# A change to a kernel

A Trainium2 kernel in raw Bass. Each change is traced through the code before it is run; then its result is given, and at the end why.

## The inputs

The reference program's inputs, by name, type and shape:

~~~text
x: float32 [50000, 64]
src: int32 [25000]
dst: int32 [25000]
edge_attr_16: float32 [25000, 16]
edge_attr_3: float32 [25000, 3]
edge_type_8: int32 [25000]
node_type_2: int32 [50000]
L0_gnn_W: float32 [4, 16, 64]
L0_gnn_W_edge: float32 [4, 16, 16]
L0_gnn_a: float32 [4, 48]
L0_gnn_ln_scale: float32 [64]
L0_gnn_ln_bias: float32 [64]
L1_gnn_We1: float32 [129, 64]
L1_gnn_be1: float32 [64]
L1_gnn_We2: float32 [64, 64]
L1_gnn_be2: float32 [64]
L1_gnn_Wa: float32 [64, 1]
L1_gnn_ba: float32 [1]
L1_gnn_Wn1: float32 [128, 64]
L1_gnn_bn1: float32 [64]
L1_gnn_Wn2: float32 [64, 64]
L1_gnn_bn2: float32 [64]
L2_gnn_W_self: float32 [64, 64]
L2_gnn_W_groups: float32 [2, 64, 64]
L3_gnn_W_self: float32 [64, 64]
L3_gnn_b_self: float32 [64]
L3_gnn_W: float32 [8, 64, 64]
L3_gnn_att_src: float32 [8, 64]
L3_gnn_att_dst: float32 [8, 64]
L3_gnn_bias: float32 [8, 64]
~~~

## The kernel

This version passes the check below. Parts that the changes do not touch are left out, as marked.

~~~python
from contextlib import ExitStack
import concourse.bass as bass
from concourse import mybir
F32 = mybir.dt.float32
BF16 = mybir.dt.bfloat16
I32 = mybir.dt.int32
ALU = mybir.AluOpType
ACT = mybir.ActivationFunctionType
AX = mybir.AxisListType
N = 50000
E = 25000
D = 64
P = 125
EJ = E // P
# ... lines 15 to 19 left out
R = 8
H = 4
HF = 16
LO = 256
HB = 98
# ... lines 25 to 28 left out
assert P * EJ == E and P * NK == N and 2 * HB * LO >= N and CH % 2 == 0 and NCH % 2 == 0
class Count:
    def __init__(self, sem):
        self.sem, self.n = sem, 0
    def up(self, ins):
        self.n += 1
        return ins.then_inc(self.sem, 1)
# ... lines 36 to 38 left out
    def __init__(self, sem, per, base=0, g=None):
        self.sem, self.per, self.base, self.n, self.g = sem, per, base, 0, g
    def up(self, ins):
        self.n += 1
        assert self.n <= self.per
        return ins.then_inc(self.sem, 1)
# ... lines 45 to 50 left out
class Graph:
    def __init__(self, nc, args, ctx):
        self.nc, self.ctx, self.a = nc, ctx, args
        self.sems, self.raised = {"waits_passed": ctx.enter_context(nc.semaphore("waits_passed"))}, []
    def sem(self, name):
        if name not in self.sems:
            self.sems[name] = self.ctx.enter_context(self.nc.semaphore(name))
        self.raised.append(self.sems[name])
        return self.sems[name]
    def once(self, name):
        return self.ctx.enter_context(self.nc.semaphore(name))
    def passed(self, eng):
        eng.sem_inc(self.sems["waits_passed"], 1)
# ... lines 64 to 71 left out
    def sb(self, name, shape, dt=F32, ctx=None):
        t = (ctx or self.ctx).enter_context(self.nc.sbuf_tensor(name, shape, dt))
        return t
    def ps(self, name, shape, dt=F32, ctx=None):
        return ctx.enter_context(self.nc.psum_tensor(name, shape, dt))
def weights(g):
    g.ident = g.sb("ident", [128, 128])
    g.identb = g.sb("identb", [128, 128], BF16)
# ... lines 80 to 100 left out
def load_and_constants(g):
# ... lines 102 to 105 left out
    with ExitStack() as ctx:
        sb = lambda n, s, d=F32: g.sb(n, s, d, ctx)
# ... lines 108 to 117 left out
        hl = sb("hl", [P, 4, EJ], I32); iot = sb("iot", [P, LO], I32)
        shift = sb("shift", [D, 128])
        ps = g.ps("prep_ps", [128, 512], F32, ctx)
        ps2 = g.ps("prep_ps2", [128, 512], F32, ctx)
        ps3 = g.ps("prep_ps3", [128, 512], F32, ctx)
        L = [0]
        PREP = 9
        with nc.Block() as block:
            @block.sync
            def _(sp):
# ... lines 128 to 144 left out
                for b, n in enumerate(("L0_gnn_ln_scale", "L0_gnn_ln_bias")):
                    load(g.lnw[:, b, :], row(a[n]).broadcast_to([P, D]))
                load(g.w1a[:, :], a["L1_gnn_We1"][0:2 * D, :])
                load(g.w1r[:, :], a["L1_gnn_We1"][2 * D:2 * D + 1, :].broadcast_to([P, D]))
# ... lines 149 to 152 left out
                load(g.ba[:, :], row(a["L1_gnn_ba"]).broadcast_to([D, 1]))
# ... lines 154 to 163 left out
                load(att3[0:D, :], a["L3_gnn_att_src"].rearrange("r f -> (r f)").rearrange("(a n) -> a n", a=1).broadcast_to([D, R * D]))
                load(att3[D:128, :], a["L3_gnn_att_dst"].rearrange("r f -> (r f)").rearrange("(a n) -> a n", a=1).broadcast_to([D, R * D]))
# ... lines 166 to 168 left out
            def _(pool):
# ... lines 170 to 173 left out
                pool_n.up(pool.iota(iot[:, :], pattern=[[1, LO]], base=0, channel_multiplier=0))
# ... lines 175 to 186 left out
            def _(v):
                def up(ins):
                    v_n.up(ins)
                v.wait_ge(pc, PREP)
                v.wait_ge(ld, L[0])
                up(v.tensor_copy(g.identb[:, :], g.ident[:, :]))
# ... lines 193 to 195 left out
                up(v.tensor_tensor(wea[:, :, :], we[:, :].unsqueeze(1).broadcast_to([D, H, HF]),
                                   abd[:, 2, :].unsqueeze(2).broadcast_to([D, H, HF]), ALU.mult))
                up(v.tensor_copy(g.wa[:, :], wacol[:, 0:1].broadcast_to([D, D])))
# ... lines 199 to 210 left out
                for s, idx in enumerate((di, si)):
                    up(v.tensor_scalar(hl[:, 2 * s, :], idx[:, :], 8, None, ALU.logical_shift_right))
                    up(v.tensor_scalar(hl[:, 2 * s + 1, :], idx[:, :], LO - 1, None, ALU.bitwise_and))
                up(v.memset(g.keys[:, :, EJ:], 0.0))
                up(v.tensor_copy(g.iota[:, :], iot[:, :]))
                up(v.tensor_copy(g.iotaf[:, :], iot[0:P, 0:R]))
                v_n.here(v)
                up(v.tensor_copy(g.keys[:, :, 0:EJ], hl[:, :, :]))
                v.wait_ge(tc, 3)
                up(v.tensor_copy(g.w0[0:D, 0:D], ps[0:D, 0:D]))
                up(v.tensor_scalar(g.w0[D:128, 0:D], ps[D:128, 0:D], -1.0, None, ALU.mult))
# ... lines 222 to 226 left out
                up(v.tensor_copy(g.n1[0:D, :], ps[0:D, 0:D]))
# ... lines 228 to 232 left out
                for h in range(H):
                    up(v.tensor_tensor(tmp[:, :, :], ea[:, :, :],
                                       wvb[:, h, :].unsqueeze(1).broadcast_to([P, EJ, 16]), ALU.mult))
# ... lines 236 to 240 left out
                up(v.tensor_tensor(g.n3[0:D, :], ps[0:D, 0:D], g.ident[0:D, 0:D], ALU.add))
# ... lines 242 to 250 left out
                up(v.tensor_copy(g.b4[:, :].rearrange("p (k d) -> p k d", k=NG),
                                 bsum[:, :].unsqueeze(1).broadcast_to([1, NG, D])))
# ... lines 253 to 255 left out
            def _(t):
# ... lines 257 to 259 left out
                t_n.up(t.transpose(ps[:, 0:D], wd[:, :, :].rearrange("p b i -> p (b i)"), g.ident[0:D, 0:D]))
# ... lines 261 to 266 left out
                t_n.up(t.transpose(ps[0:D, 0:D], ws2[:, :], g.ident[0:D, 0:D]))
                t_n.up(t.matmul(ps3[:, 0:R], shift[:, :], u3[0:D, 0:R], start=True, stop=True))
def histogram(g):
    sem = g.sem
    onehot, used, filled, zeroed = sem("hist_onehot"), sem("hist_used"), sem("hist_filled"), sem("hist_zeros")
    vc, tc = sem("base_vector"), sem("base_tensor")
    with ExitStack() as ctx:
        hi = [g.sb(f"h_hi{b}", [P, 2, 2 * HB], BF16, ctx) for b in range(2)]
        lo = [g.sb(f"h_lo{b}", [P, 2, LO], BF16, ctx) for b in range(2)]
        zero = g.sb("h_zero", [P, 512], BF16, ctx)
        incl = g.sb("incl", [HB, 2, 2, LO], F32, ctx)
        total = g.sb("row_total", [HB, 2, 2], F32, ctx)
        prev = g.sb("row_prev", [HB, 2, 2], F32, ctx)
        before = g.sb("before", [HB, HB], F32, ctx)
        cnt = [g.ps(f"count{s}", [HB, 512], F32, ctx) for s in range(2)]
        rows = g.ps("rows", [HB, 4], F32, ctx)
        with g.nc.Block() as block:
            @block.vector
            def _(v):
                v.memset(zero[:, :], 0.0).then_inc(zeroed, 1)
                v.sem_inc(used, 2)
                with v.Fori(0, EJ // 2) as i:
                    for b in range(2):
                        j = i * 2 + b
                        v.wait_ge(used, j + 1)
                        for s in range(2):
                            v.tensor_scalar(hi[b][:, s, :], g.iota[:, 0:2 * HB],
                                            g.keys[:, 2 * s, bass.ds(j, 1)], None, ALU.is_equal)
                            last = v.tensor_scalar(lo[b][:, s, :], g.iota[:, :],
                                                   g.keys[:, 2 * s + 1, bass.ds(j, 1)], None, ALU.is_equal)
                        last.then_inc(onehot, 1)
                n = Count(vc)
                n.up(v.memset(prev[:, :, :], 0.0))
                v.wait_ge(filled, 1)
                n.here(v)
                for s in range(2):
                    for h in range(2):
                        n.up(v.tensor_tensor_scan(incl[:, s, h, :], g.ones[0:HB, 0:1].broadcast_to([HB, LO]),
                                                  cnt[s][:, h * LO:(h + 1) * LO], 0.0, ALU.mult, ALU.add))
                n.here(v)
                n.up(v.tensor_copy(total[:, :, :], incl[:, :, :, LO - 1]))
                n.here(v)
                n.up(v.tensor_copy(prev[:, :, 1], total[:, :, 0]))
                v.wait_ge(tc, 1)
                for s in range(2):
                    n.up(v.tensor_tensor(g.base[:, s, :], incl[:, s, :, :].rearrange("p h l -> p (h l)"),
                                         cnt[s][:, :], ALU.subtract))
                n.here(v)
                for s in range(2):
                    for h in range(2):
                        k = 2 * s + h
                        n.up(v.tensor_scalar(g.base[:, s, h * LO:(h + 1) * LO],
                                             g.base[:, s, h * LO:(h + 1) * LO], rows[:, k:k + 1], None, ALU.add))
            @block.gpsimd
            def _(pool):
                n = Count(g.sem("before_mask"))
                n.up(pool.memset(before[:, :], 1.0))
                n.here(pool)
                n.up(pool.affine_select(out=before[:, :], in_=before[:, :], compare_op=ALU.is_gt, fill=0.0,
                                        base=0, pattern=[[1, HB]], channel_multiplier=-1))
                g.before_sem = n.sem
                n.up(pool.memset(g.strict[:, :], 1.0))
                n.here(pool)
                n.up(pool.affine_select(out=g.strict[:, :], in_=g.strict[:, :], compare_op=ALU.is_gt, fill=0.0,
                                        base=0, pattern=[[1, P]], channel_multiplier=-1))
            @block.tensor
            def _(t):
                t.wait_ge(zeroed, 1)
                for s in range(2):
                    t.matmul(cnt[s][:, :], zero[:, 0:HB], zero[:, :], start=True, stop=False,
                             skip_group_check=True)
                with t.Fori(0, EJ // 2) as i:
                    for b in range(2):
                        t.wait_ge(onehot, i * 2 + b + 1)
                        for s in range(2):
                            for h in range(2):
                                last = t.matmul(cnt[s][:, h * LO:(h + 1) * LO], hi[b][:, s, h * HB:(h + 1) * HB],
                                                lo[b][:, s, :], start=False, stop=False, skip_group_check=True)
                        last.then_inc(used, 1)
                for s in range(2):
                    last = t.matmul(cnt[s][:, :], zero[:, 0:HB], zero[:, :], start=False, stop=True,
                                    skip_group_check=True)
                last.then_inc(filled, 1)
                t.wait_ge(g.before_sem, 2)
                t.wait_ge(vc, 7)
                t.matmul(rows[:, :], before[:, :], total[:, :, :].rearrange("p s h -> p (s h)"),
                         start=True, stop=False)
                t.matmul(rows[:, :], g.ones[0:HB, 0:HB], prev[:, :, :].rearrange("p s h -> p (s h)"),
# ... lines 355 to 385 stand in the diff
        with g.nc.Block() as block:
            @block.vector
            def _(v):
# ... lines 389 to 472 stand in the diff
                            for k in range(RC):
                                pool.indirect_dma_start(
                                    out=g.sorted[s][:, :],
                                    out_offset=bass.IndirectOffsetOnAxis(ap=pidx[b][:, s, k:k + 1], axis=0),
                                    in_=stage[b][:, k, :], in_offset=None,
                                    bounds_check=E - 1, oob_is_err=False).then_inc(sent[b], 16)
                for b in range(2):
                    pool.wait_ge(sent[b], EJ * 16)
            @block.sync
            def _(sp):
                sp.wait_ge(zeroed, 2)
                with sp.Fori(0, NK // 16) as i:
                    for b in range(2):
                        k = i * 16 + 8 * b
                        sp.wait_ge(x_out[b], i * 16)
                        sp.dma_start(cp[b][:, :, 0, :], xin[:, bass.ds(k, 8), :]).then_inc(x_in[b], 16)
                    for b in range(2):
                        k = i * 16 + 8 * b
                        sp.wait_ge(x_in[b], i * 16 + 16)
                        sp.dma_start(t0[:, bass.ds(k, 8), :, :], cp[b][:, :, :, :]).then_inc(x_out[b], 16)
                for b in range(2):
                    sp.wait_ge(x_out[b], NK // 16 * 16)
def read_orders(g):
    ld, pc, vc = g.sem("orders_loaded"), g.sem("orders_pool"), g.sem("orders_vector")
    with ExitStack() as ctx:
        nxt = [g.sb(f"next{s}", [P, 1], F32, ctx) for s in range(2)]
        prv = [g.sb(f"prev{s}", [P, 1], F32, ctx) for s in range(2)]
        rec = [g.sb(f"sorted_rec{s}", [P, EJ, REC], F32, ctx) for s in range(2)]
        same = g.sb("same_next", [P, EJ], F32, ctx)
        rowf = g.sb("rowf", [P, EJ], F32, ctx)
        with g.nc.Block() as block:
            @block.gpsimd
            def _(pool):
                for s in range(2):
                    pool.memset(nxt[s][:, :], -1.0).then_inc(pc, 1)
                    pool.memset(prv[s][:, :], -1.0).then_inc(pc, 1)
            @block.sync
            def _(sp):
                sp.wait_ge(pc, 4)
                for s, f in ((0, DST), (1, SRC)):
                    flat = g.sorted[s].rearrange("(p j) r -> p j r", p=P)
                    sp.dma_start(rec[s][:, :, :], flat).then_inc(ld, 16)
                    sp.dma_start(prv[s][1:P, :], flat[0:P - 1, EJ - 1, f:f + 1],
                                 allow_slow_non_contiguous=True).then_inc(ld, 16)
                    sp.dma_start(nxt[s][0:P - 1, :], flat[1:P, 0, f:f + 1],
                                 allow_slow_non_contiguous=True).then_inc(ld, 16)
            @block.vector
            def _(v):
                n = Count(vc)
                v.wait_ge(ld, 96)
                for s, f in ((0, DST), (1, SRC)):
                    key = rec[s][:, :, f]
                    for k, e in ((0, SRC), (1, DST)):
                        n.up(v.tensor_copy(g.row1[s][:, k, :], rec[s][:, :, e]))
                        n.up(v.tensor_scalar(g.row2[s][:, k, :], rec[s][:, :, e], 2.0, None, ALU.mult))
                    n.up(v.tensor_tensor(g.cont[s][:, 1:], key[:, 1:], key[:, 0:EJ - 1], ALU.is_equal))
                    n.up(v.tensor_tensor(g.cont[s][:, 0:1], key[:, 0:1], prv[s][:, :], ALU.is_equal))
                    n.here(v)
                    n.up(v.tensor_tensor(same[:, 0:EJ - 1], key[:, 0:EJ - 1], key[:, 1:], ALU.is_equal))
                    n.up(v.tensor_tensor(same[:, EJ - 1:], key[:, EJ - 1:], nxt[s][:, :], ALU.is_equal))
                    n.up(v.tensor_scalar(rowf[:, :], key, 2.0, 1.0, ALU.mult, ALU.add))
                    n.here(v)
                    n.up(v.scalar_tensor_tensor(rowf[:, :], same[:, :], SKIP, rowf[:, :], ALU.mult, ALU.add))
                    if s == 0:
                        n.up(v.tensor_copy(g.goes_on[:, :], same[:, :]))
                    n.here(v)
                    n.up(v.tensor_copy(g.out_row[s][:, :], rowf[:, :]))
                    n.up(v.tensor_tensor_scan(g.open[s][:, :], g.cont[s][:, :], g.ones[0:P, 0:1].broadcast_to([P, EJ]),
                                              1.0, ALU.mult, ALU.mult))
                    n.here(v)
                n.up(v.tensor_copy(g.etype[:, :], rec[0][:, :, TYPE]))
                n.up(v.tensor_copy(g.radial[:, :], rec[1][:, :, RADIAL]))
                n.up(v.tensor_copy(g.attn[:, :, :], rec[0][:, :, ATT:ATT + H].rearrange("p j h -> p h j")))
                n.here(v)
def gather(pool, g, name, rows, table, i, b, c, idx, dst, free, ready, n, sides, width=D):
    pool.wait_ge(free, c + 1)
    g.passed(pool)
    for k in range(sides):
        n.up(pool.tensor_copy(idx[:, k, :], rows[:, k, bass.ds(c * G, G)]))
    n.here(pool, i)
    for t in range(G):
        for k in range(sides):
            pool.indirect_dma_start(out=dst[:, t, k * width:(k + 1) * width], out_offset=None, in_=table,
                                    in_offset=bass.IndirectOffsetOnAxis(ap=idx[:, k, t:t + 1], axis=0),
                                    bounds_check=2 * N - 1 if table is not g.x_rows else N - 1,
                                    oob_is_err=False).then_inc(ready[b], 16)
def edges(g, layer):
    sem = lambda n: g.sem(f"{n}_e")
    row_free, row_ready, copied = sem("rows_free"), [g.once(f"rows_ready{b}_e{layer}") for b in range(2)], sem("idx_copied")
    turned, turned_out, turned_free = sem("turned"), sem("turned_out"), sem("turned_free")
# ... lines 563 to 565 left out
    with ExitStack() as ctx:
        sb = lambda n, s, d=F32: g.sb(f"{n}_e{layer}", s, d, ctx)
        ps = lambda n, s, d=F32: g.ps(f"{n}_e{layer}", s, d, ctx)
# ... lines 569 to 571 left out
        tp = [ps(f"tp{b}", [128, G * P]) for b in range(2)]
        src_rows = (g.row1 if layer == 0 else g.row2)[order]
        table = {0: g.x_rows, 1: g.tab[1], 3: g.tab[3]}.get(layer)
        if layer == 0:
            W = D + 2 * H
            out = [ps(f"out{b}", [P, G, W]) for b in range(2)]
        if layer == 1:
            out = [ps(f"out{b}", [P, G, D]) for b in range(2)]
            h_ps = [ps(f"h{k}", [D, G * P]) for k in range(3)]
# ... lines 581 to 584 left out
        if layer == 2:
            lrow = [sb(f"lrow{b}", [P, G, g.LW]) for b in range(2)]
            pick = sb("pick", [P, 2, G])
            out = [ps(f"out{b}", [P, G, D]) for b in range(2)]
            masked, picked = sem("masked"), sem("picked")
        if layer == 3:
            hr = [ps(f"hr{b}", [P, R * D]) for b in range(2)]
            sc = [ps(f"sc{b}", [P, G, 2 * R]) for b in range(2)]
# ... lines 593 to 596 left out
        with g.nc.Block() as block:
            @block.gpsimd
            def _(pool):
                n = LoopCount(copied, 2 * sides, g=g)
                with pool.Fori(0, CH // 2) as i:
# ... lines 602 to 607 left out
            def _(t):
                if layer != 2:
                    t.sem_inc(row_free, 2)
                t.sem_inc(turned_free, 2)
                with t.Fori(0, CH // 2) as i:
                    for b in range(2):
                        c = i * 2 + b
                        if layer == 2:
                            t.wait_ge(masked, c + 1)
                        else:
                            t.wait_ge(row_ready[b], i * (32 * G) + 32 * G)
                        for k in range(G):
                            last = t.transpose(tp[b][:, k * P:(k + 1) * P], rows[b][:, k, :], g.ident[0:P, 0:P])
                        last.then_inc(turned, 1)
                        if layer != 2:
                            t.wait_ge(turned, c + 1)
                            t.sem_inc(row_free, 1)
                        t.wait_ge(turned_out, c + 1)
                        if layer == 0:
                            t.wait_ge(made_free, c + 1)
                            for k in range(G):
                                last = t.matmul(out[b][:, k, :], xt[b][:, k * P:(k + 1) * P], g.w0[:, :],
                                                start=True, stop=True)
                            last.then_inc(made, 1)
                            t.wait_ge(made, c + 1)
                            t.sem_inc(turned_free, 1)
                        if layer == 1:
# ... lines 635 to 639 left out
                            t.sem_inc(turned_free, 1)
# ... lines 641 to 648 left out
                            for k in range(G):
                                last = t.transpose(out[b][:, k, :], msg[:, k * P:(k + 1) * P], g.ident[0:D, 0:D])
                            last.then_inc(made, 1)
                        if layer == 2:
                            t.wait_ge(made_free, c + 1)
                            for k in range(G):
                                last = t.matmul(out[b][:, k, :], xt[b][:, k * P:(k + 1) * P], g.wg[:, :],
                                                start=True, stop=True)
                            last.then_inc(made, 1)
                            t.wait_ge(made, c + 1)
                            t.sem_inc(turned_free, 1)
                        if layer == 3:
                            t.wait_ge(made_free, c + 1)
                            for k in range(G):
                                last = t.matmul(sc[b][:, k, :], xt[b][:, k * P:(k + 1) * P], g.w3s[:, :],
                                                start=True, stop=True)
                            last.then_inc(made, 1)
# ... lines 666 to 670 left out
                            t.sem_inc(turned_free, 1)
            @block.scalar
            def _(a):
                with a.Fori(0, CH // 2) as i:
                    for b in range(2):
                        c = i * 2 + b
                        a.wait_ge(turned, c + 1)
                        a.wait_ge(turned_free, c + 1)
                        a.activation(xt[b][:, :], tp[b][:, :], ACT.Copy).then_inc(turned_out, 1)
# ... lines 680 to 687 left out
            def _(v):
                v.sem_inc(made_free, 2)
                if layer == 2:
                    v.sem_inc(row_free, 2)
                if layer == 3:
                    v.sem_inc(hr_free, 2)
# ... lines 694 to 696 left out
                with v.Fori(0, CH // 2) as i:
                    for b in range(2):
                        c = i * 2 + b
                        at = bass.ds(c * G, G)
                        if layer == 1:
                            v.tensor_tensor(diag[b][:, :, :], g.ident[0:P, 0:P].unsqueeze(1).broadcast_to([P, G, P]),
                                            g.radial[:, at].unsqueeze(2).broadcast_to([P, G, P]), ALU.mult
# ... lines 704 to 707 left out
                        if layer == 2:
                            v.wait_ge(row_ready[b], i * (16 * G) + 16 * G)
                            v.wait_ge(turned, c)
                            for k in range(2):
                                n.up(v.tensor_scalar(pick[:, k, :], lrow[b][:, :, D], float(k), None, ALU.is_equal))
                            n.here(v, i)
                            for k in range(2):
                                last = v.tensor_tensor(rows[b][:, :, k * D:(k + 1) * D], lrow[b][:, :, 0:D],
                                                       pick[:, k, :].unsqueeze(2).broadcast_to([P, G, D]), ALU.mult)
                            last.then_inc(masked, 1)
                            v.wait_ge(masked, c + 1)
                            v.sem_inc(row_free, 1)
# ... lines 720 to 726 left out
                        if layer == 3:
                            n.up(v.tensor_tensor(pick[b][:, :, :], g.iotaf[:, 0:R].unsqueeze(1).broadcast_to([P, G, R]),
                                                 g.etype[:, at].unsqueeze(2).broadcast_to([P, G, R]), ALU.is_equal))
                            n.here(v, i)
                            for k in range(2):
                                last = v.tensor_tensor(psc[:, k, :, :], sc[b][:, :, k * R:(k + 1) * R],
                                                       pick[b][:, :, :], ALU.mult)
                            n.up(last)
                            n.here(v, i)
                            v.sem_inc(made_free, 1)
                            n.up(v.tensor_reduce(g.score[:, 0:2, at], psc[:, :, :, :], AX.X, ALU.add))
                            for k in range(G):
                                v.wait_ge(hr_ready, c * G + k + 1)
                                n.up(v.tensor_tensor(prod[k % 2][:, :].rearrange("p (r f) -> p r f", r=R),
                                                     hr[k % 2][:, :].rearrange("p (r f) -> p r f", r=R),
                                                     pick[b][:, k, :].unsqueeze(2).broadcast_to([P, R, D]),
                                                     ALU.mult))
                                n.here(v, i)
                                v.sem_inc(hr_free, 1)
                                n.up(v.tensor_reduce(g.val[:, bass.ds(c * G + k, 1), :].rearrange("p a f -> p (a f)"),
# ... lines 747 to 749 left out
def carry_on(eng, n, turned, g, k, A, B, C, out, a_sb, row, a_ps, b_ps, c_ps, op0, op1, init, back=False):
    n.here(eng)
    g.carries.append(n.n)
    eng.wait_ge(turned, 2 * k + 1)
# ... lines 754 to 762 left out
    eng.wait_ge(turned, 2 * k + 2)
    n.up(eng.tensor_copy(out, c_ps[0:P, 0:C]))
    n.here(eng)
def turn_carries(t, g, vec, turned, sizes, A, B, row, a_ps, b_ps, c_ps):
    for k, (C, back) in enumerate(sizes):
        t.wait_ge(vec, g.carries[2 * k])
        t.transpose(a_ps[0:C, 0:P], A[:, 0:C], g.ident[0:P, 0:P])
        t.transpose(b_ps[0:C, 0:P], B[:, 0:C], g.ident[0:P, 0:P]).then_inc(turned, 1)
        t.wait_ge(vec, g.carries[2 * k + 1])
        off = 1 if back else 0
        t.transpose(c_ps[0:P, 0:C], row[0:C, off:off + P], g.ident[0:C, 0:C]).then_inc(turned, 1)
def segments(g, layer):
# ... lines 775 to 777 left out
    BC = lambda ap, *s: ap.broadcast_to(list(s))
    with ExitStack() as ctx:
        sb = lambda n, s, d=F32: g.sb(f"{n}_m{layer}", s, d, ctx)
        A, B, a_sb, row = sb("A", [P, D]), sb("B", [P, D]), sb("a_sb", [D, P]), sb("row", [D, P + 1])
        a_ps, b_ps, c_ps = [g.ps(f"{n}_m{layer}", [128, 128], F32, ctx) for n in ("a_ps", "b_ps", "c_ps")]
# ... lines 783 to 790 left out
        if layer == 3:
            C = R
            mask, neg, y = sb("mask", [P, R, EJ]), sb("neg", [P, R, EJ]), sb("y", [P, R, EJ])
# ... lines 794 to 801 left out
        with g.nc.Block() as block:
            @block.vector
            def _(v):
# ... lines 805 to 809 left out
                def up(ins):
                    n.up(ins)
                    n.here(v)
# ... lines 813 to 817 left out
                if layer == 0:
# ... lines 819 to 840 left out
                    up(v.tensor_tensor(fac[:, :, :], fac[:, :, :], BC(cont[:, :].unsqueeze(1), P, H, EJ), ALU.mult))
                    up(v.tensor_tensor(d[:, :, :], wself[:, :, :], BC(first[:, :].unsqueeze(1), P, H, EJ), ALU.mult))
# ... lines 843 to 854 left out
                    for h in range(H):
                        part = g.val[:, :, h * HF:(h + 1) * HF]
                        up(v.tensor_tensor(part, part, BC(w[:, h, :].unsqueeze(2), P, EJ, HF), ALU.mult))
                if layer == 3:
# ... lines 859 to 861 left out
                    up(v.tensor_tensor(mask[:, :, :], BC(g.iotaf[:, 0:R].unsqueeze(2), P, R, EJ),
                                       BC(g.etype[:, :].unsqueeze(1), P, R, EJ), ALU.is_equal))
                    up(v.tensor_scalar(neg[:, :, :], mask[:, :, :], 1.0, BIG, ALU.subtract, ALU.mult))
                    up(v.tensor_tensor(y[:, :, :], mask[:, :, :], BC(sel[:, :].unsqueeze(1), P, R, EJ), ALU.mult))
# ... lines 866 to 871 left out
                    def to_all_edges():
                        up(v.tensor_tensor(f[:, :, :], f[:, :, :], BC(ends[:, :].unsqueeze(1), P, R, EJ), ALU.mult))
# ... lines 874 to 882 left out
                        up(v.tensor_tensor(y[:, :, :], y[:, :, :], mask[:, :, :], ALU.mult))
# ... lines 884 to 897 left out
                    up(v.tensor_tensor(y[:, :, :], mask[:, :, :], BC(w[:, :].unsqueeze(1), P, R, EJ), ALU.mult))
# ... lines 899 to 910 left out
                    up(v.tensor_tensor(g.val[:, :, :], g.val[:, :, :], BC(w[:, :].unsqueeze(2), P, EJ, D), ALU.mult))
                flat = g.val[:, :, :].rearrange("p j f -> p f j")
                if layer == 0:
                    for h in range(H):
                        with v.Fori(0, HF) as k:
                            col = flat[:, bass.ds(k + h * HF, 1), :].rearrange("p a j -> p (a j)")
                            v.tensor_tensor_scan(col, fac[:, h, :], col, 0.0, ALU.mult, ALU.add).then_inc(scans, 1)
                else:
                    with v.Fori(0, D) as k:
                        col = flat[:, bass.ds(k, 1), :].rearrange("p a j -> p (a j)")
# ... lines 921 to 930 left out
            def _(a):
                if layer == 0:
                    a.wait_ge(vec, g.exp_in)
                    for x in (fac, w, wself):
                        last = a.activation(x[:, :, :], x[:, :, :], ACT.Exp)
                    last.then_inc(sca, 1)
                if layer == 3:
                    a.wait_ge(vec, g.exp_in)
                    for x in (w, es):
                        last = a.activation(x[:, :], x[:, :], ACT.Exp)
                    last.then_inc(sca, 1)
# ... lines 942 to 944 left out
def scatter(g, layer):
# ... lines 946 to 949 left out
    with ExitStack() as ctx:
        stage = [g.sb(f"stage{b}_s{layer}", [P, G, D], F32, ctx) for b in range(2)]
        idx = [g.sb(f"idx{b}_s{layer}", [P, G], I32, ctx) for b in range(2)]
        with g.nc.Block() as block:
            @block.vector
            def _(v):
                n = LoopCount(step, 2 * (3 if layer == 0 else 2))
                with v.Fori(0, CH // 2) as i:
                    for b in range(2):
                        c = i * 2 + b
                        at = bass.ds(c * G, G)
                        v.wait_ge(sent[b], i * (16 * G))
                        if layer == 0:
                            for h in range(H):
                                f = slice(h * HF, (h + 1) * HF)
                                last = v.tensor_tensor(stage[b][:, :, f],
                                                       g.carry[:, f].unsqueeze(1).broadcast_to([P, G, HF]),
                                                       g.reach[:, h, at].unsqueeze(2).broadcast_to([P, G, HF]), ALU.mult)
                            n.up(last)
                        else:
                            n.up(v.tensor_tensor(stage[b][:, :, :], g.carry[:, :].unsqueeze(1).broadcast_to([P, G, D]),
                                                 opn[:, at].unsqueeze(2).broadcast_to([P, G, D]), ALU.mult))
# ... lines 972 to 974 left out
                        if layer == 0:
                            for h in range(H):
                                f = slice(h * HF, (h + 1) * HF)
                                last = v.tensor_tensor(stage[b][:, :, f], stage[b][:, :, f],
                                                       g.rz[:, h, at].unsqueeze(2).broadcast_to([P, G, HF]), ALU.mult)
                            n.up(last)
                            n.here(v, i)
                        v.sem_inc(staged, 1)
            @block.gpsimd
            def _(pool):
                n = LoopCount(copied, 2, g=g)
                with pool.Fori(0, CH // 2) as i:
                    for b in range(2):
# ... lines 988 to 990 left out
                        n.up(pool.tensor_copy(idx[b][:, :], g.out_row[order][:, bass.ds(c * G, G)]))
# ... lines 992 to 994 left out
                        for k in range(G):
                            pool.indirect_dma_start(out=g.tab[layer],
                                                    out_offset=bass.IndirectOffsetOnAxis(ap=idx[b][:, k:k + 1], axis=0),
# ... lines 998 to 1001 left out
def nodes(g, layer):
    sem = lambda n: g.sem(f"{n}_n")
    row_in, row_free, turned, turned_out = [sem(f"in{b}") for b in range(2)], sem("free"), sem("turned"), sem("turned_out")
    made, made_free, step, sca, pst = sem("made"), sem("made_free"), sem("steps"), sem("squares"), sem("pool")
    y_done, sent = sem("y_done"), [g.once(f"sent{b}_n{layer}") for b in range(2)]
    zeroed, relu_done = sem("zeroed"), sem("relu_done")
    norms = 2 if layer == 0 else 1
    HG = NG // 2
    with ExitStack() as ctx:
        sb = lambda n, s, d=F32: g.sb(f"{n}_n{layer}", s, d, ctx)
        ps = lambda n, s, d=F32: g.ps(f"{n}_n{layer}", s, d, ctx)
        rows = [sb(f"rows{b}", [P, NG, 2 * D]) for b in range(2)]
        xt = [sb(f"xt{k}", [128, HG * P]) for k in range(2)]
        tp = [ps(f"tp{k}", [128, HG * P]) for k in range(2)]
        out = [ps(f"out{b}", [P, NG, D]) for b in range(2)]
# ... lines 1017 to 1021 left out
        if layer == 1:
            h_ps = [ps(f"h{k}", [D, HG * P]) for k in range(2)]
# ... lines 1024 to 1028 left out
        src = g.tab[layer].rearrange("(p k t) d -> p k (t d)", p=P, t=2)
        if layer < 3:
            dst = g.tab[layer + 1].rearrange("(p k t) d -> p k t d", p=P, t=2)
        else:
            dst = g.out.rearrange("(p k) d -> p k d", p=P)
        with g.nc.Block() as block:
            @block.sync
            def _(sp):
                with sp.Fori(0, NCH // 2) as i:
                    for b in range(2):
                        sp.wait_ge(row_free, i * 2 + b + 1)
                        sp.dma_start(rows[b][:, :, :], src[:, bass.ds((i * 2 + b) * NG, NG), :]).then_inc(row_in[b], 16)
            @block.tensor
            def _(t):
                if layer == 1:
                    t.wait_ge(one_row, 2)
                with t.Fori(0, NCH // 2) as i:
                    for b in range(2):
                        c = i * 2 + b
                        t.wait_ge(row_in[b], i * 16 + 16)
                        for k in range(2):
                            for j in range(HG):
                                last = t.transpose(tp[k][:, j * P:(j + 1) * P], rows[b][:, k * HG + j, :],
                                                   g.ident[0:P, 0:P])
                            last.then_inc(turned, 1)
                        if layer == 1:
                            for k in range(2):
                                t.wait_ge(turned_out, c * 2 + k + 1)
# ... lines 1057 to 1059 left out
                        for k in range(2):
                            if layer == 1:
                                t.wait_ge(hidden_out, c * 2 + k + 1)
                            else:
                                t.wait_ge(turned_out, c * 2 + k + 1)
                            for j in range(HG):
                                o = out[b][:, k * HG + j, :]
                                e0 = slice(j * P, (j + 1) * P)
                                if layer == 1:
                                    t.matmul(o, h_sb[k][:, e0], g.wn2[:, :], start=True, stop=False)
                                    last = t.matmul(o, xt[k][0:D, e0], g.ident[0:D, 0:D], start=False, stop=True)
                                elif layer == 3:
                                    t.matmul(o, g.ones[0:1, 0:P], g.b4[:, 0:D], start=True, stop=False)
                                    last = t.matmul(o, xt[k][:, e0], rhs[:, :], start=False, stop=True)
                                else:
                                    last = t.matmul(o, xt[k][:, e0], rhs[:, :], start=True, stop=True)
                        last.then_inc(made, 1)
            @block.scalar
            def _(a):
                with a.Fori(0, NCH // 2) as i:
                    for b in range(2):
                        c = i * 2 + b
                        for k in range(2):
                            a.wait_ge(turned, c * 2 + k + 1)
                            a.wait_ge(made, c)
                            a.activation(xt[k][:, :], tp[k][:, :], ACT.Copy).then_inc(turned_out, 1)
# ... lines 1086 to 1100 left out
            def _(v):
                v.sem_inc(row_free, 2)
                v.sem_inc(made_free, 2)
# ... lines 1104 to 1109 left out
                def norm(i, c, x, k, b):
# ... lines 1111 to 1113 left out
                    n.up(v.tensor_tensor(cd[:, :, :], x, st[:, 1, :].unsqueeze(2).broadcast_to(B3), ALU.add))
# ... lines 1115 to 1117 left out
                with v.Fori(0, NCH // 2) as i:
                    for b in range(2):
                        c = i * 2 + b
                        v.wait_ge(made, c + 1)
                        if layer == 0:
# ... lines 1123 to 1126 left out
                            v.sem_inc(made_free, 1)
                            norm(i, c, u[:, :, :], 0, b)
                            v.wait_ge(y_done, c * 2 + 1)
                            n.up(v.tensor_tensor(u[:, :, :], y[b][:, :, 0, :],
                                                 g.lnw[:, 0, :].unsqueeze(1).broadcast_to(B3), ALU.mult)); n.here(v, i)
                            n.up(v.tensor_tensor(u[:, :, :], u[:, :, :],
                                                 g.lnw[:, 1, :].unsqueeze(1).broadcast_to(B3), ALU.add)); n.here(v, i)
                            v.wait_ge(turned, c * 2 + 2)
                            n.up(v.tensor_tensor(u[:, :, :], u[:, :, :], rows[b][:, :, 0:D], ALU.add))
                            n.here(v, i)
                            v.sem_inc(row_free, 1)
                            norm(i, c, u[:, :, :], 1, b)
                        else:
                            norm(i, c, out[b][:, :, :], 0, b)
                            v.wait_ge(turned, c * 2 + 2)
                            v.sem_inc(made_free, 1)
                            v.sem_inc(row_free, 1)
            @block.gpsimd
            def _(pool):
                m = Count(zeroed)
# ... lines 1147 to 1153 left out
                with pool.Fori(0, NCH // 2) as i:
                    for b in range(2):
                        c = i * 2 + b
                        for k in range(norms):
# ... lines 1158 to 1164 left out
                            pool.tensor_tensor(y[b][:, :, 0, :], cd[:, :, :],
                                               rs[:, :].unsqueeze(2).broadcast_to([P, NG, D]), ALU.mult
# ... lines 1167 to 1169 left out
                        if layer == 1:
# ... lines 1171 to 1173 left out
                            pool.tensor_copy(lab[b][:, :, D:D + 1], g.label[:, bass.ds(c * NG, NG)].unsqueeze(2)
# ... lines 1175 to 1177 left out
                            pool.dma_start(g.labelled.rearrange("(p k) d -> p k d", p=P)[:, bass.ds(c * NG, NG), :],
                                           lab[b][:, :, :]).then_inc(lab_sent[b], 16)
                        if layer < 3:
                            pool.dma_start(dst[:, bass.ds(c * NG, NG), :, :], y[b][:, :, :, :]).then_inc(sent[b], 16)
                        else:
                            pool.dma_start(dst[:, bass.ds(c * NG, NG), :], y[b][:, :, 0, :]).then_inc(sent[b], 16)
# ... lines 1184 to 1187 left out
def build(nc, args, out, tables, labelled, sorted_, layers=4):
    with ExitStack() as ctx:
        g = Graph(nc, args, ctx)
        g.x_rows, g.out, g.tab, g.labelled, g.sorted = args["x"], out, tables, labelled, sorted_
# ... lines 1192 to 1203 left out
        with ExitStack() as sorting:
            g.rec = g.sb("rec", [P, EJ, REC], F32, sorting)
            g.keys = g.sb("keys", [P, 4, EJ + 1], F32, sorting)
            g.iota = g.sb("iota", [P, LO], BF16, sorting)
            g.base = g.sb("base", [HB, 2, 2 * LO], F32, sorting)
            g.strict = g.sb("strict", [P, P], F32, sorting)
# ... lines 1210 to 1239 left out
~~~

## The check

Each version is built for the chip and then run in the instruction-level simulator with its race detector on. The run must end, and the outputs must be finite and agree with the reference within bounds. A version can fail by a data race, a semaphore race, a deadlock, NaN or inf, wrong values, a read of memory that it has not written, or a refusal by the build. The simulator fills memory that was never written with NaN and refuses most reads of bytes that still belong to an earlier tile.

## Change 1, to the kernel above

~~~diff
--- before.py
+++ after.py
@@ -355,31 +355,29 @@
                          start=False, stop=True).then_inc(tc, 1)
 def rank_and_scatter(g):
     sem = g.sem
-    onehot, counted = sem("rank_onehot"), sem("rank_counted")
-    turned, turned_out = [sem(f"rank_turned{s}") for s in range(2)], [sem(f"rank_turned_out{s}") for s in range(2)]
-    same, masked = [sem(f"rank_same{s}") for s in range(2)], [sem(f"rank_masked{s}") for s in range(2)]
-    table_up, table_out = [sem(f"table_up{s}") for s in range(2)], [sem(f"table_out{s}") for s in range(2)]
-    looked, placed = [sem(f"rank_looked{s}") for s in range(2)], sem("rank_placed")
-    summed = sem("rank_summed")
+    two = lambda n: [sem(f"{n}{s}") for s in range(2)]
+    onehot, placed, summed = sem("rank_onehot"), sem("rank_placed"), sem("rank_summed")
+    turned, turned_out, same, masked = sem("rank_turned"), sem("rank_turned_out"), sem("rank_same"), sem("rank_masked")
+    table_up, table_out, looked = two("table_up"), two("table_out"), two("rank_looked")
     staged, sent = sem("rank_staged"), [g.once(f"rank_sent{b}") for b in range(2)]
-    x_in, x_out, zeroed = [sem(f"x_in{b}") for b in range(2)], [sem(f"x_out{b}") for b in range(2)], sem("cp_zero")
+    x_in, x_out, zeroed = two("x_in"), two("x_out"), sem("cp_zero")
     RC = 4
     with ExitStack() as ctx:
         hi = [g.sb(f"r_hi{b}", [P, 2, 2 * HB], BF16, ctx) for b in range(2)]
         lo = [g.sb(f"r_lo{b}", [P, 2, LO], BF16, ctx) for b in range(2)]
-        hit = [g.sb(f"hi_t{s}", [HB, 2, P], F32, ctx) for s in range(2)]
-        hitb = [g.sb(f"hi_tb{s}", [HB, 2, P], BF16, ctx) for s in range(2)]
-        tab = [g.sb(f"tab_sb{s}", [HB, 512], F32, ctx) for s in range(2)]
-        eq = [g.sb(f"eq{s}", [P, P], BF16, ctx) for s in range(2)]
+        hit = [g.sb(f"hi_t{b}", [HB, 2, 2, P], F32, ctx) for b in range(2)]
+        hitb = g.sb("hi_tb", [HB, 2, 2, P], BF16, ctx)
+        tab = [[g.sb(f"tab_sb{s}{b}", [HB, 512], F32, ctx) for b in range(2)] for s in range(2)]
+        eq = g.sb("eq", [P, 2, P], BF16, ctx)
         junk = g.sb("rank_junk", [P, LO], F32, ctx)
-        one = g.sb("one_place", [P, 2], F32, ctx)
-        place = g.sb("place", [P, 2, EJ], F32, ctx)
+        one = g.sb("one_place", [P, 2, 2], F32, ctx)
+        place = g.sb("place", [P, EJ, 2], F32, ctx)
         pidx = [g.sb(f"pidx{b}", [P, 2, RC], I32, ctx) for b in range(2)]
         stage = [g.sb(f"rstage{b}", [P, RC, REC], F32, ctx) for b in range(2)]
         cp = [g.sb(f"cp{b}", [P, 8, 2, D], F32, ctx) for b in range(2)]
-        t_ps = [g.ps(f"hit_ps{s}", [HB, 2, 128], BF16, ctx) for s in range(2)]
-        e_ps = [g.ps(f"eq_ps{s}", [P, P], F32, ctx) for s in range(2)]
-        l_ps = [g.ps(f"look_ps{s}", [P, LO], F32, ctx) for s in range(2)]
+        t_ps = g.ps("hit_ps", [HB, 2, 2, 128], BF16, ctx)
+        e_ps = g.ps("eq_ps", [P, 2, P], F32, ctx)
+        l_ps = [[g.ps(f"look_ps{s}{b}", [P, LO], F32, ctx) for b in range(2)] for s in range(2)]
         tab_ps = [g.ps(f"tab_ps{s}", [HB, 512], F32, ctx) for s in range(2)]
         xin = g.a["x"].rearrange("(p k) d -> p k d", p=P)
         t0 = g.tab[0].rearrange("(p k t) d -> p k t d", p=P, t=2)
@@ -389,84 +387,109 @@
                 n = Count(zeroed)
                 n.up(v.memset(cp[0][:, :, 1, :], 0.0))
                 n.up(v.memset(cp[1][:, :, 1, :], 0.0))
-                v.sem_inc(counted, 2)
+                v.sem_inc(placed, 2)
+                def onehots(b, j):
+                    for s in range(2):
+                        v.tensor_scalar(hi[b][:, s, :], g.iota[:, 0:2 * HB],
+                                        g.keys[:, 2 * s, bass.ds(j, 1)], None, ALU.is_equal)
+                        v.tensor_scalar(lo[b][:, s, :], g.iota[:, :],
+                                        g.keys[:, 2 * s + 1, bass.ds(j, 1)], None, ALU.is_equal
+                                        ).then_inc(onehot, 1)
+                def mask():
+                    v.tensor_tensor(eq[:, :, :], e_ps[:, :, :], g.strict[:, :].unsqueeze(1).broadcast_to([P, 2, P]),
+                                    ALU.mult).then_inc(masked, 1)
+                onehots(0, 0)
+                v.wait_ge(same, 1)
+                mask()
                 with v.Fori(0, EJ // 2) as i:
                     for b in range(2):
                         j = i * 2 + b
-                        v.wait_ge(counted, j + 1)
-                        for s in range(2):
-                            v.tensor_scalar(hi[b][:, s, :], g.iota[:, 0:2 * HB],
-                                            g.keys[:, 2 * s, bass.ds(j, 1)], None, ALU.is_equal)
-                            v.tensor_scalar(lo[b][:, s, :], g.iota[:, :],
-                                            g.keys[:, 2 * s + 1, bass.ds(j, 1)], None, ALU.is_equal
-                                            ).then_inc(onehot, 1)
-                        for s in range(2):
-                            v.wait_ge(same[s], j + 1)
-                            v.tensor_tensor(eq[s][:, :], e_ps[s][:, :], g.strict[:, :], ALU.mult
-                                            ).then_inc(masked[s], 1)
                         for s in range(2):
                             v.wait_ge(looked[s], j + 1)
-                            v.wait_ge(placed, j * 2 + s)
-                            v.tensor_tensor_reduce(junk[:, :], l_ps[s][:, :], lo[b][:, s, :], 1.0, 0.0,
-                                                   ALU.mult, ALU.add, one[:, s:s + 1]).then_inc(summed, 1)
+                        onehots(1 - b, j + 1)
+                        for s in range(2):
+                            v.wait_ge(looked[s], j + 2)
+                            v.tensor_tensor_reduce(junk[:, :], l_ps[s][b][:, :], lo[b][:, s, :], 1.0, 0.0,
+                                                   ALU.mult, ALU.add, one[:, b, s:s + 1]).then_inc(summed, 1)
                             v.wait_ge(summed, j * 2 + s + 1)
-                            v.tensor_copy(place[:, s, bass.ds(j, 1)], one[:, s:s + 1]).then_inc(placed, 1)
+                        v.tensor_copy(place[:, bass.ds(j, 1), :], one[:, b, :].unsqueeze(1)).then_inc(placed, 1)
+                        v.wait_ge(same, j + 2)
+                        mask()
             @block.tensor
             def _(t):
                 for s in range(2):
                     t.matmul(tab_ps[s][:, :], g.ident[0:HB, 0:HB], g.base[:, s, :], start=True, stop=False,
                              skip_group_check=True).then_inc(table_up[s], 1)
+                    t.sem_inc(looked[s], 1)
+                def turn(b):
+                    for s in range(2):
+                        for h in range(2):
+                            last = t.transpose(t_ps[:, s, h, 0:P], hi[b][:, s, h * HB:(h + 1) * HB], g.identb[0:P, 0:P])
+                    last.then_inc(turned, 1)
+                def match():
+                    for s in range(2):
+                        for h in range(2):
+                            last = t.matmul(e_ps[:, s, :], hitb[:, s, h, :], hitb[:, s, h, :], start=(h == 0), stop=(h == 1))
+                    last.then_inc(same, 1)
+                t.wait_ge(onehot, 2)
+                turn(0)
+                t.wait_ge(turned_out, 2)
+                match()
                 with t.Fori(0, EJ // 2) as i:
                     for b in range(2):
                         j = i * 2 + b
                         for s in range(2):
-                            t.wait_ge(onehot, j * 2 + s + 1)
-                            t.transpose(t_ps[s][:, 0, 0:P], hi[b][:, s, 0:HB], g.identb[0:P, 0:P])
-                            t.transpose(t_ps[s][:, 1, 0:P], hi[b][:, s, HB:2 * HB], g.identb[0:P, 0:P]
-                                        ).then_inc(turned[s], 1)
-                        for s in range(2):
-                            t.wait_ge(turned_out[s], j * 2 + 2)
-                            t.matmul(e_ps[s][:, :], hitb[s][:, 0, :], hitb[s][:, 0, :], start=True, stop=False)
-                            t.matmul(e_ps[s][:, :], hitb[s][:, 1, :], hitb[s][:, 1, :], start=False, stop=True
-                                     ).then_inc(same[s], 1)
-                        for s in range(2):
                             t.wait_ge(table_out[s], j + 1)
-                            t.wait_ge(placed, j * 2)
-                            t.matmul(l_ps[s][:, :], hit[s][:, 0, :], tab[s][:, 0:LO], start=True, stop=False)
-                            t.matmul(l_ps[s][:, :], hit[s][:, 1, :], tab[s][:, LO:], start=False, stop=False)
                             for h in range(2):
                                 last = t.matmul(tab_ps[s][:, h * LO:(h + 1) * LO],
                                                 hi[b][:, s, h * HB:(h + 1) * HB], lo[b][:, s, :],
                                                 start=False, stop=False, skip_group_check=True)
                             last.then_inc(table_up[s], 1)
+                        t.wait_ge(onehot, j * 2 + 4)
+                        turn(1 - b)
+                        t.wait_ge(placed, j + 1)
                         for s in range(2):
-                            t.wait_ge(masked[s], j + 1)
-                            last = t.matmul(l_ps[s][:, :], eq[s][:, :], lo[b][:, s, :], start=False, stop=True)
-                            last.then_inc(looked[s], 1)
-                        t.wait_ge(placed, j * 2 + 2)
-                        t.sem_inc(counted, 1)
+                            t.matmul(l_ps[s][b][:, :], hit[b][:, s, 0, :], tab[s][b][:, 0:LO], start=True, stop=False)
+                            t.matmul(l_ps[s][b][:, :], hit[b][:, s, 1, :], tab[s][b][:, LO:], start=False, stop=False)
+                            t.wait_ge(masked, j + 1)
+                            t.matmul(l_ps[s][b][:, :], eq[:, s, :], lo[b][:, s, :], start=False, stop=True
+                                     ).then_inc(looked[s], 1)
+                        t.wait_ge(turned_out, j * 2 + 4)
+                        match()
             @block.scalar
             def _(a):
-                with a.Fori(0, EJ) as j:
-                    for s in range(2):
-                        a.wait_ge(turned[s], j + 1)
-                        a.wait_ge(table_up[s], j + 1)
-                        a.activation(hit[s][:, :, :], t_ps[s][:, :, 0:P], ACT.Copy).then_inc(turned_out[s], 1)
-                        a.activation(hitb[s][:, :, :], t_ps[s][:, :, 0:P], ACT.Copy).then_inc(turned_out[s], 1)
-                    for s in range(2):
-                        a.activation(tab[s][:, :], tab_ps[s][:, :], ACT.Copy).then_inc(table_out[s], 1)
+                def copy_turned(b):
+                    part = t_ps[:, :, :, 0:P]
+                    a.activation(hit[b][:, :, :, :], part, ACT.Copy).then_inc(turned_out, 1)
+                    a.activation(hitb[:, :, :, :], part, ACT.Copy).then_inc(turned_out, 1)
+                def copy_table(s, b):
+                    a.activation(tab[s][b][:, :], tab_ps[s][:, :], ACT.Copy).then_inc(table_out[s], 1)
+                for s in range(2):
+                    a.wait_ge(table_up[s], 1)
+                    copy_table(s, 0)
+                a.wait_ge(turned, 1)
+                copy_turned(0)
+                with a.Fori(0, EJ // 2) as i:
+                    for b in range(2):
+                        j = i * 2 + b
+                        for s in range(2):
+                            a.wait_ge(table_up[s], j + 2)
+                            a.wait_ge(looked[s], j + 1)
+                            copy_table(s, 1 - b)
+                        a.wait_ge(turned, j + 2)
+                        copy_turned(1 - b)
             @block.gpsimd
             def _(pool):
                 n = LoopCount(staged, 6, g=g)
                 with pool.Fori(0, EJ // (2 * RC)) as i:
                     for b in range(2):
                         c = i * 2 + b
-                        pool.wait_ge(placed, c * (2 * RC) + 2 * RC)
+                        pool.wait_ge(placed, c * RC + (RC + 2))
                         g.passed(pool)
                         pool.wait_ge(sent[b], i * (32 * RC))
                         g.passed(pool)
                         for s in range(2):
-                            n.up(pool.tensor_copy(pidx[b][:, s, :], place[:, s, bass.ds(c * RC, RC)]))
+                            n.up(pool.tensor_copy(pidx[b][:, s, :], place[:, bass.ds(c * RC, RC), s]))
                         n.up(pool.tensor_copy(stage[b][:, :, :], g.rec[:, bass.ds(c * RC, RC), :]))
                         n.here(pool, i)
                         for s in range(2):
~~~

### Trace

1. Hunks in order.
- Hunk 1: `turned`, `turned_out`, `same`, `masked` become single semaphores and `counted` goes. `hit` and `tab` get a buffer per `b`. `hitb`, `eq`, `t_ps`, `e_ps` hold both `s` in one tensor. `l_ps` becomes four tensors, `one` is `[P,2,2]`, `place` is `[P,EJ,2]`.
- Hunk 2, vector: `placed` is preset to 2. A prologue runs `onehots(0,0)` and `mask()`. Trip j builds one-hots for j+1.
- Tensor: `looked[s]` is preset to 1. The prologue runs `turn(0)` and `match()`. The table update moves ahead of the look-up.
- Scalar: prologue copies, then copies for j+1.
- Pool: new `placed` threshold, new `place` slice.

2. PSUM space. `t_ps` is 2·2·128·2 = 1024 B, `e_ps` is 2·125·4 = 1000 B, each `l_ps` is 1024 B, each `tab_ps` is 2048 B. That is 1+1+4+2 = 8 tensors, none above one bank, against 8 banks. It fits exactly even at a bank each. Each transpose output starts at a multiple of 256 B and keeps the earlier 125-element run. SBUF growth is about 6 KiB per partition; the total cannot be formed.

3. Index past the end. At j = 199, `onehots(0, 200)` reads `g.keys[:, ·, 200]`. `keys` is `[P, 4, EJ + 1]` and `v.memset(g.keys[:, :, EJ:], 0.0)` writes that column. The extra one-hots are turned and matched, but j = 200 is never added to the table or looked up.

4. Counts. After trip j: `onehot` = 2j+4, `turned` = j+2, `turned_out` = 2j+4, `same` = j+2, `masked` = j+2, `table_up[s]` = j+2, `table_out[s]` = j+2, `looked[s]` = j+2, `placed` = j+3.
- Prologue: vector gives `onehot` 2, tensor turns, scalar copies both tables and gives `turned_out` 2, `match` gives `same` 1, `mask` gives `masked` 1.
- Trip 0: vector passes `looked` ≥ 1 on the preset and gives `onehot` 4. Tensor has `table_out` ≥ 1, updates, turns, passes `placed` ≥ 1 and `masked` ≥ 1, gives `looked` 2. Scalar has `table_up` 2 and `turned` 2, gives `turned_out` 4. `match` gives `same` 2.
- Trip 199: tensor needs `table_out` 200, `onehot` 402, `placed` 200, `masked` 200, `turned_out` 402; vector needs `looked` 201, `same` 201. Each is reached by the producer's trip 198 or 199, so no cycle forms.
- Each preset `sem_inc` precedes, in program order, its own engine's later increments of that semaphore.

5. `hi`/`lo` reuse. Do the one-hots for j+1 overwrite `hi[1-b]`, `lo[1-b]` while trip j−1 reads them? Tensor readers are the update at j−1, the turn at j−2 and the `eq` matmul at j−1. `v.wait_ge(looked[s], j + 1)` for both `s` needs the last look-up matmul of j−1. The Trainium skill, "PSUM — Partial Sum Buffer", states that matmuls start and complete in program order, which covers the earlier ones. The vector reader, the reduce at j−1, is closed by `v.wait_ge(summed, ...)`.

6. `tab_ps` and `tab`. The update at j waits `table_out[s]` ≥ j+1, the copy holding columns below j. The next copy waits `table_up[s]` ≥ j+2. Bank accesses alternate strictly. `copy_table(s, 1 - b)` overwrites what the look-up at j−1 read; `a.wait_ge(looked[s], j + 1)` closes it. The look-up at j reads `tab[s][b]`, written by the copy that `table_out[s]` ≥ j+1 counts. At j = 0 it holds the base alone, at j = 1 base plus column 0, as before the change.

7. `t_ps`, `hit`, `hitb`.
- `turn(1 - b)` at j overwrites `t_ps`. Scalar's previous two reads are covered by `t.wait_ge(turned_out, 2j+2)` at the end of trip j−1, or by the prologue wait for 2.
- `copy_turned(1 - b)` overwrites `hit[1-b]` (read at look-up j−1) and `hitb` (read by the `match` ending trip j−1). `a.wait_ge(turned, j + 2)` is raised by a later transpose, itself a matmul in transpose mode, so in-order completion covers both.
- The look-up at j reads `hit[b]`, complete at `turned_out` 2j+2, already waited.

8. `e_ps` and `eq`.
- Does `match` at the end of j overwrite `e_ps` while the previous `mask` reads it? That mask raises `masked` to j+1, and `t.wait_ge(masked, j + 1)` stands earlier in the same trip.
- `mask` at the end of j overwrites `eq`, read by both look-ups of j. Vector has waited `looked[s]` ≥ j+2 for both.
- Mask against the previous mask: `same` ≥ j+2 follows tensor's `masked` wait.
- Two groups share the `e_ps` bank. The s = 0 group finishes (h = 0, 1) before s = 1 starts. The second `start` clears bits, not data, so columns 0..124 stay valid and s = 1 overwrites, then adds. No groups are open together.
- `mask` has one PSUM input and a broadcast SBUF input, 250 elements out, a legal form.

9. `l_ps`. The look-up at j overwrites `l_ps[s][b]`, read by the reduces at j−2. `placed` ≥ j+1, less the preset 2, means j−1 copies, up to column j−2, and that copy follows both `summed` waits. At j = 2 the wait is 3, the copy of column 0. While vector reads `l_ps[0][b]`, tensor writes `l_ps[1][b]`, `l_ps[·][1-b]`, `e_ps` or `t_ps`. These are separate tensors, and step 2 leaves room for a bank each.

10. `one`, `junk`, `place`. Each reduce is followed by its `summed` wait, so `junk` writes are ordered and the copy reads finished accumulators. The removed line is `v.wait_ge(placed, j * 2 + s)`. Does the reduce at j+2 overwrite `one[:, b, :]` while the copy at j still reads it? Vector no longer waits on `placed` itself. Tensor at j+2 waits `placed` ≥ j+3, which is exactly the copy at j. It then raises `looked[s]` to j+4, which vector waits for before that reduce. The chain orders the pair.

11. Pool. Chunk c needs columns 4c..4c+3, so 4c+4 copies plus 2: `c * RC + (RC + 2)`. At c = 0 that is 6; at c = 49 it is 202, the final value of `placed`. `place[:, ds, s]` is a stride-2 SBUF read of shape `[P, 4]`, matching `pidx[b][:, s, :]`. Later copies write other columns. The `staged` count of 6 per trip is unchanged.

12. Tail and semaphore reuse. The last `mask`, `copy_table` and `copy_turned` have no waiter inside the block. Block exit and the resetting of raised semaphores are in lines left out.

13. Weighing. No fault was found in the printed lines: counts close, values match the old order, and eight PSUM tensors fit eight banks. The riskiest new access is the rewrite of `one[:, b, :]` after the removed `placed` wait. It is closed by `t.wait_ge(placed, j + 1)` followed by `v.wait_ge(looked[s], j + 2)`. The remaining risk is how the detector and builder treat transitive order and the shared `e_ps` bank. The version is expected to pass.

Verdict before the run: it passes the check (chance of passing: 77 in 100).

### Result

The version passed the check.

## Why change 1 passed

A near version failed with a data race:

~~~text
PsumBankConflict: PSUM bank conflict (core 0): Activation READ(hit_ps) and the earlier PE WRITE(hit_ps) both use PSUM bank 0, partitions 0-31, and nothing orders them: the earlier instruction is PE instruction #818 and engine Activation is only synchronized with PE instructions through #816.
Prior Instruction I-493 :  PE Matmult out=[dt.bfloat16@hit_ps_set+384:[[512, 98], [1, 125]]] in=[dt.bfloat16@identb_set:[[128, 125], [1, 125]], dt.bfloat16@r_hi0_set+294:[[392, 125], [1, 98]]] start_tensor_calc=True stop_tensor_calc=True is_transpose=True tile_size=(128, 128) tile_position=(0, 0)  update:S[rank_turned1]++1
[cut]
~~~

From that version to this one (the hunks that bear on the fault; 3 others are left out):

~~~diff
--- before.py
+++ after.py
@@ -358,5 +358,5 @@
     two = lambda n: [sem(f"{n}{s}") for s in range(2)]
     onehot, placed, summed = sem("rank_onehot"), sem("rank_placed"), sem("rank_summed")
-    turned, turned_out, same, masked = two("rank_turned"), two("rank_turned_out"), two("rank_same"), two("rank_masked")
+    turned, turned_out, same, masked = sem("rank_turned"), sem("rank_turned_out"), sem("rank_same"), sem("rank_masked")
     table_up, table_out, looked = two("table_up"), two("table_out"), two("rank_looked")
     staged, sent = sem("rank_staged"), [g.once(f"rank_sent{b}") for b in range(2)]
@@ -423,18 +422,18 @@
                              skip_group_check=True).then_inc(table_up[s], 1)
                     t.sem_inc(looked[s], 1)
-                def turn(s, b):
-                    t.transpose(t_ps[:, s, 0, 0:P], hi[b][:, s, 0:HB], g.identb[0:P, 0:P])
-                    t.transpose(t_ps[:, s, 1, 0:P], hi[b][:, s, HB:2 * HB], g.identb[0:P, 0:P]
-                                ).then_inc(turned[s], 1)
-                def match(s):
-                    t.matmul(e_ps[:, s, :], hitb[s][:, 0, :], hitb[s][:, 0, :], start=True, stop=False)
-                    t.matmul(e_ps[:, s, :], hitb[s][:, 1, :], hitb[s][:, 1, :], start=False, stop=True
-                             ).then_inc(same[s], 1)
-                for s in range(2):
-                    t.wait_ge(onehot, s + 1)
-                    turn(s, 0)
-                for s in range(2):
-                    t.wait_ge(turned_out[s], 2)
-                    match(s)
+                def turn(b):
+                    for s in range(2):
+                        for h in range(2):
+                            last = t.transpose(t_ps[:, s, h, 0:P], hi[b][:, s, h * HB:(h + 1) * HB], g.identb[0:P, 0:P])
+                    last.then_inc(turned, 1)
+                def match():
+                    for s in range(2):
+                        for h in range(2):
+                            last = t.matmul(e_ps[:, s, :], hitb[:, s, h, :], hitb[:, s, h, :], start=(h == 0), stop=(h == 1))
+                    last.then_inc(same, 1)
+                t.wait_ge(onehot, 2)
+                turn(0)
+                t.wait_ge(turned_out, 2)
+                match()
                 with t.Fori(0, EJ // 2) as i:
                     for b in range(2):
@@ -447,22 +446,21 @@
                                                 start=False, stop=False, skip_group_check=True)
                             last.then_inc(table_up[s], 1)
-                        for s in range(2):
-                            t.wait_ge(onehot, j * 2 + s + 3)
-                            turn(s, 1 - b)
+                        t.wait_ge(onehot, j * 2 + 4)
+                        turn(1 - b)
                         t.wait_ge(placed, j + 1)
                         for s in range(2):
-                            t.matmul(l_ps[s][b][:, :], hit[s][b][:, 0, :], tab[s][b][:, 0:LO], start=True, stop=False)
-                            t.matmul(l_ps[s][b][:, :], hit[s][b][:, 1, :], tab[s][b][:, LO:], start=False, stop=False)
-                            t.wait_ge(masked[s], j + 1)
-                            t.matmul(l_ps[s][b][:, :], eq[s][:, :], lo[b][:, s, :], start=False, stop=True
+                            t.matmul(l_ps[s][b][:, :], hit[b][:, s, 0, :], tab[s][b][:, 0:LO], start=True, stop=False)
+                            t.matmul(l_ps[s][b][:, :], hit[b][:, s, 1, :], tab[s][b][:, LO:], start=False, stop=False)
+                            t.wait_ge(masked, j + 1)
+                            t.matmul(l_ps[s][b][:, :], eq[:, s, :], lo[b][:, s, :], start=False, stop=True
                                      ).then_inc(looked[s], 1)
-                        for s in range(2):
-                            t.wait_ge(turned_out[s], j * 2 + 4)
-                            match(s)
+                        t.wait_ge(turned_out, j * 2 + 4)
+                        match()
             @block.scalar
             def _(a):
-                def copy_turned(s, b):
-                    a.activation(hit[s][b][:, :, :], t_ps[:, s, :, 0:P], ACT.Copy).then_inc(turned_out[s], 1)
-                    a.activation(hitb[s][:, :, :], t_ps[:, s, :, 0:P], ACT.Copy).then_inc(turned_out[s], 1)
+                def copy_turned(b):
+                    part = t_ps[:, :, :, 0:P]
+                    a.activation(hit[b][:, :, :, :], part, ACT.Copy).then_inc(turned_out, 1)
+                    a.activation(hitb[:, :, :, :], part, ACT.Copy).then_inc(turned_out, 1)
                 def copy_table(s, b):
                     a.activation(tab[s][b][:, :], tab_ps[s][:, :], ACT.Copy).then_inc(table_out[s], 1)
@@ -470,6 +468,6 @@
                     a.wait_ge(table_up[s], 1)
                     copy_table(s, 0)
-                    a.wait_ge(turned[s], 1)
-                    copy_turned(s, 0)
+                a.wait_ge(turned, 1)
+                copy_turned(0)
                 with a.Fori(0, EJ // 2) as i:
                     for b in range(2):
@@ -479,7 +477,6 @@
                             a.wait_ge(looked[s], j + 1)
                             copy_table(s, 1 - b)
-                        for s in range(2):
-                            a.wait_ge(turned[s], j + 2)
-                            copy_turned(s, 1 - b)
+                        a.wait_ge(turned, j + 2)
+                        copy_turned(1 - b)
             @block.gpsimd
             def _(pool):
~~~

The change puts both sides' transposes into one PSUM tensor, `t_ps` of shape `[HB, 2, 2, 128]` in bf16, 1024 B per partition and so inside one bank. The deciding rule is in the Trainium skill, "PSUM — Partial Sum Buffer": two engines on one bank and quadrant collide even at disjoint columns. The message applies the same rule.

In the near version ScalarE waited `a.wait_ge(turned[s], 1)` and read `t_ps[:, s, :, 0:P]`, while `turn(s, b)` for the other side could still be writing that bank. The message names that write: I-493, offset 384 = (2·1+1)·128, so s = 1, h = 1, updating `rank_turned1`. ScalarE was synchronized through #816, two instructions before #818, likely the last transpose of s = 0, and likely in the prologue.

Here `turn(b)` issues all four transposes and only `last.then_inc(turned, 1)` signals. The same skill page states that matmuls complete in program order. So `a.wait_ge(turned, 1)` and `a.wait_ge(turned, j + 2)` cover every write before `copy_turned` reads. The next `turn` follows `t.wait_ge(turned_out, 2)` in the prologue or `t.wait_ge(turned_out, j * 2 + 4)` in the loop, each of which counts both copies. `e_ps` is handled alike, with one `same` and one `masked`. The kernel before the change had a separate `t_ps[s]` tensor per side. No chip run is shown.

The trace in hindsight. Steps 5 to 10 decided it, closing each buffer reuse with a printed wait. Step 7 checked the overwrite of `t_ps` but never asked whether ScalarE's read waits for both sides' transposes in the shared bank. That is where the near version failed, and step 13 ranked `one[:, b, :]` riskiest instead.

Step 4 has one false phrase, "reached by the producer's trip 198 or 199": `placed` is j+3, so 200 comes at vector's trip 197. Step 12 is false about `copy_turned`: its last call raises `turned_out` to 402, and tensor waits for that at j = 199 in `t.wait_ge(turned_out, j * 2 + 4)`; only the last `mask` and `copy_table` have no waiter. Step 9's list of tensor writes is also wrong: during the reduce at j, `turn` and the look-up of j+1 are held by `t.wait_ge(onehot, j * 2 + 4)` of trip j+1, so `t_ps` and `l_ps[·][1-b]` are not written then, while `tab_ps`, which the list omits, can be.

Step 9 (bank placement) and step 12 (block exit, semaphore reset) rested on unprinted code. The pass settles these, the transitive order in step 10 and the shared `e_ps` bank, for the simulator only.

To carry over. When separate PSUM tensors are merged into one bank and share its quadrants, check that each reader is ordered after the last earlier TensorE write to that bank and quadrant, and that the next write is ordered after all reads of it, even where the columns are disjoint.
